# A change to a kernel

A Trainium2 kernel in Tile. Each change is traced through the code before it is run; then its result is given, and at the end why.

## The inputs

From the reference program:

~~~python
kernel_name = 'mk_hybrid_d1_jaxref_r8_52dbc0'
~~~

The reference program's inputs, by name, type and shape:

~~~text
L0_attn_a_x: float32 [4, 1024, 128]
L0_attn_a_Wq: float32 [128, 128]
L0_attn_a_Wk: float32 [128, 128]
L0_attn_a_Wv: float32 [128, 128]
L0_attn_a_Wo: float32 [128, 128]
L0_attn_b_ln_g: float32 [128]
L0_attn_b_ln_b: float32 [128]
L0_attn_b_W_in: float32 [128, 512]
L0_attn_b_conv_w: float32 [256, 4]
L0_attn_b_conv_b: float32 [256]
L0_attn_b_W_xp: float32 [256, 40]
L0_attn_b_W_dt: float32 [8, 256]
L0_attn_b_b_dt: float32 [256]
L0_attn_b_A_log: float32 [256, 16]
L0_attn_b_D_param: float32 [256]
L0_attn_b_W_out: float32 [256, 128]
L0_attn_b_res_scale: float32 [1]
L0_ffn_k0: bool [256, 512]
L0_ffn_k1: bool [512, 512]
L0_ffn_k2: bool [512, 128]
L0_ffn_s0: float32 []
L0_ffn_s1: float32 []
L0_ffn_s2: float32 []
~~~

## The kernel

This version passes the check below.

~~~python
from contextlib import ExitStack, contextmanager
from itertools import chain
import concourse.bass as bass
import concourse.tile as tile
from concourse import bass_utils, mybir
from concourse._compat import with_exitstack
F32 = mybir.dt.float32
BF16 = mybir.dt.bfloat16
I32 = mybir.dt.int32
U8 = mybir.dt.uint8
F32R = mybir.dt.float32r
AF = mybir.ActivationFunctionType
ALU = mybir.AluOpType
AX = mybir.AxisListType
PSUM = bass.MemoryType.PSUM
P = 128
B, T, C = 4, 1024, 128
NP = B // 2
R = 64
NT = T // R
H, HD = 16, 8
W = 32
SCALE = HD**-0.5
NEG = -1.0e30
EPS = 1e-5
FF = 512
E, N, DC, DR = 256, 16, 4, 8
NH = E // P
CH = 512
@with_exitstack
def hybrid_kernel(ctx: ExitStack, tc: tile.TileContext, x, Wq, Wk, Wv, Wo, ln_g, ln_b, W_in, conv_w,
                  conv_b, W_xp, W_dt, b_dt, A_log, D_param, W_out, res_scale, k0, k1, k2, s0, s1, s2, out):
    nc = tc.nc
    keep = []
    class InOrder:
        def __init__(self, engine):
            self.engine = engine
        def __getattr__(self, name):
            def issue(*args, **kwargs):
                ins = getattr(self.engine, name)(*args, **kwargs)
                return tc.keep_in_program_order(ins) if keep else ins
            return issue
    ve, te, sc, gp = (InOrder(e) for e in (nc.vector, nc.tensor, nc.scalar, nc.gpsimd))
    const = ctx.enter_context(tc.tile_pool(name="const", bufs=1))
    xpool = ctx.enter_context(tc.tile_pool(name="xpool", bufs=1))
    small = ctx.enter_context(tc.tile_pool(name="small", bufs=4))
    dram = ctx.enter_context(tc.tile_pool(name="dram", bufs=1, space=bass.MemoryType.DRAM))
    pools = []
    def bank(name):
        return pools[-1].tile([P, CH], F32, tag="ps", name=name)
    @contextmanager
    def banks(n):
        with tc.tile_pool(name=f"psum{len(pools)}", bufs=n, space=PSUM) as pool:
            pools.append(pool)
            yield
            pools.pop()
    xs = []
    for bp in range(NP):
        t = xpool.tile([P, NT, C], F32, tag=f"x{bp}", name=f"x{bp}")
        xs.append(t)
    def load_x(bp, cs, second):
        for c in cs:
            for b2 in range(2):
                (second if b2 else nc.sync).dma_start(
                    xs[bp][b2 * R : (b2 + 1) * R, 4 * c : 4 * c + 4, :],
                    x[2 * bp + b2].rearrange("(m r) c -> r m c", r=R)[:, 4 * c : 4 * c + 4, :],
                )
    ident = const.tile([P, P], F32, name="ident")
    prev_mask = const.tile([P, W], I32, name="prev_mask")
    own_t = const.tile([P, W], F32, name="own_t")
    prev_t = const.tile([P, W], F32, name="prev_t")
    k0s = const.tile([P, 2, FF], U8, name="k0s")
    k1s = const.tile([P, 4, FF], U8, name="k1s")
    k2s = const.tile([P, 4, C], U8, name="k2s")
    scal = const.tile([P, 4], F32, name="scal")
    def load_mlp():
        for t, k in ((k0s, k0), (k1s, k1), (k2s, k2)):
            nc.sync.dma_start(t, k.rearrange("(i p) f -> p i f", p=P))
        for i, s in enumerate((s0, s1, s2, res_scale)):
            nc.sync.dma_start(scal[:, i : i + 1], s.partition_broadcast(P))
    def tables():
        with tc.tile_pool(name="setup", bufs=1) as setup:
            row = setup.tile([P, P], I32, name="row")
            gp.iota(row, pattern=[[0, P]], base=0, channel_multiplier=1)
            col = setup.tile([P, P], I32, name="col")
            gp.iota(col, pattern=[[1, P]], base=0, channel_multiplier=0)
            ve.tensor_tensor(ident, row, col, ALU.is_equal)
            row31 = row
            ve.tensor_single_scalar(row31, row, 31, op=ALU.bitwise_and)
            ve.tensor_tensor(prev_mask, col[:, :W], row31[:, :W], ALU.is_gt)
            ve.tensor_tensor(own_t, col[:, :W], row31[:, :W], ALU.is_ge)
            ve.tensor_tensor(prev_t, row31[:, :W], col[:, :W], ALU.is_gt)
            ve.tensor_copy(spread_ids[:, 0], row31[:, :N])
            ve.tensor_copy(spread_ids[:, 1], col[:, N : 2 * N])
    spread_ids = const.tile([P, 2, N], I32, name="spread_ids")
    neg = const.tile([P, 1], F32, name="neg")
    nc.gpsimd.memset(neg, NEG)
    warm = const.tile([P, 1], F32, name="warm")
    minus_half = const.tile([P, 8], F32, name="minus_half")
    nc.gpsimd.memset(minus_half, -0.5)
    one_t = const.tile([P, 1], F32, name="one_t")
    nc.gpsimd.memset(one_t, 1.0)
    def ln_sums(src, name):
        n = src.shape[1]
        st = small.tile([P, n, 6], F32, tag="st", name=f"st_{name}")
        mv = small.tile([P, n, 2], F32, tag="mv", name=f"mv_{name}")
        for i in range(n):
            if i % 2 == 0:
                yield Piece(ve=0.9)
            ve.bn_stats(st[:, i, :], src[:, i, :])
            ve.bn_aggr(mv[:, i, :], st[:, i, :])
        return mv
    def ln_stats(src, name):
        n = src.shape[1]
        mv = yield from ln_sums(src, name)
        yield Piece(gp=1.7)
        rs = small.tile([P, 2, n], F32, tag="rs", name=f"rs_{name}")
        gp.tensor_scalar_add(rs[:, 0], mv[:, :, 1], EPS)
        gp.tensor_tensor(rs[:, 0], rs[:, 0], minus_half[:, :n], ALU.pow)
        gp.tensor_scalar_mul(rs[:, 1], mv[:, :, 0], -1.0)
        gp.tensor_mul(rs[:, 1], rs[:, 1], rs[:, 0])
        yield Piece()
        return rs
    def ln_apply(dst, src, scale, bias):
        for i in range(src.shape[1]):
            sc.activation(
                dst[:, i, :], src[:, i, :], AF.Identity, bias=bias[:, i : i + 1], scale=scale[:, i : i + 1]
            )
    def attention(actx):
        wp = actx.enter_context(tc.tile_pool(name="attw", bufs=1))
        ap2 = actx.enter_context(tc.tile_pool(name="att2", bufs=2))
        ap3 = actx.enter_context(tc.tile_pool(name="att3", bufs=3))
        pw = actx.enter_context(tc.tile_pool(name="attps", bufs=1, space=PSUM))
        pr = actx.enter_context(tc.tile_pool(name="attpr", bufs=5, space=PSUM))
        tiles = [(bp, m) for bp in range(NP) for m in range(NT)]
        HB = H // 2
        def spare(name):
            return pr.tile([P, CH], F32, tag="pr", name=name)
        kxs = [wp.tile([P, 4, HB, P], F32, name=f"kx{i}") for i in range(2)]
        VQ = W + 4
        vbs = [wp.tile([P, 16, 4, VQ], F32, name=f"vb{i}") for i in range(2)]
        wqkv = wp.tile([P, 3, C], F32, name="wqkv")
        woT = wp.tile([P, C], F32, name="woT")
        wsrc = ap3.tile([P, 4, C], F32, name="wsrc", tag="prod")
        load_x(0, (0,), nc.scalar)
        for i, w in enumerate((Wq, Wk, Wv, Wo)):
            (nc.sync if i % 2 else nc.scalar).dma_start(wsrc[:, i], w)
        sc.activation(warm, neg, AF.Exp)
        load_x(0, range(1, NT // 4), nc.sync)
        load_x(1, range(NT // 4), nc.sync)
        tables()
        def weights_in():
            wt = spare("wt")
            for i in range(4):
                te.transpose(wt[:, i * C : (i + 1) * C], wsrc[:, i], ident)
            sc.copy(wqkv.rearrange("p i c -> p (i c)"), wt[:, : 3 * C])
            sc.copy(woT, wt[:, 3 * C :])
        norms, sums = {}, {}
        def stats(cc, tiles_of=range(4)):
            bp, c = divmod(cc, NT // 4)
            if cc not in sums:
                sums[cc] = small.tile([P, 4, 2], F32, tag="mva", name=f"mva{cc}", bufs=2)
            mv = sums[cc]
            for i in tiles_of:
                st = small.tile([P, 6], F32, tag="sta", name=f"sta{cc}_{i}", bufs=2)
                ve.bn_stats(st, xs[bp][:, 4 * c + i, :])
                ve.bn_aggr(mv[:, i, :], st)
        def scales(cc):
            mv = sums.pop(cc)
            rs = norms[cc] = small.tile([P, 2, 4], F32, tag="rsa", name=f"rsa{cc}", bufs=2)
            gp.tensor_scalar_add(rs[:, 0], mv[:, :, 1], EPS)
            gp.tensor_tensor(rs[:, 0], rs[:, 0], minus_half[:, :4], ALU.pow)
            gp.tensor_scalar_mul(rs[:, 1], mv[:, :, 0], -1.0)
            gp.tensor_mul(rs[:, 1], rs[:, 1], rs[:, 0])
        gp.memset(kxs[0], 0.0)
        for cc in range(2):
            stats(cc)
            scales(cc)
        gp.memset(kxs[1], 0.0)
        for t in vbs:
            gp.memset(t, 0.0)
            for a in range(4):
                gp.memset(t[a * W : (a + 1) * W, :, :, W + a : W + a + 1], 1.0)
        kv = [ap2.tile([P, NT, 2 * C], F32, name=f"kv{bp}", tag="kv") for bp in range(NP)]
        vS = [ap2.tile([P, C, NT], F32, name=f"vS{bp}", tag="vS") for bp in range(NP)]
        prep = {}
        def prep_steps(cc):
            bp, c = divmod(cc, NT // 4)
            yield
            xn = ap2.tile([P, 4, C], F32, name=f"xn{cc}", tag="xn")
            rs = norms.pop(cc)
            for i in range(4):
                sc.activation(
                    xn[:, i, :], xs[bp][:, 4 * c + i, :], AF.Identity, bias=rs[:, 1, i : i + 1],
                    scale=rs[:, 0, i : i + 1],
                )
            yield
            tp = spare(f"tp{cc}")
            for i in range(4):
                te.transpose(tp[:, i * P : (i + 1) * P], xn[:, i, :], ident)
            yield
            xnT = ap2.tile([P, CH], F32, name=f"xnT{cc}", tag="xnT")
            sc.copy(xnT, tp)
            yield
            pq, pk = spare(f"pq{cc}"), spare(f"pk{cc}")
            te.matmul(pk, wqkv[:, 1, :], xnT, start=True, stop=True)
            te.matmul(pq, wqkv[:, 0, :], xnT, start=True, stop=True)
            def project(i):
                pn = spare(f"pn{cc}_{i}")
                te.matmul(
                    pn[:, : 3 * C], xnT[:, i * P : (i + 1) * P], wqkv.rearrange("p i c -> p (i c)"),
                    start=True, stop=True,
                )
                return pn
            qs = ap2.tile([P, 4, C], F32, name=f"qs{cc}", tag="qs")
            def keep_rows(i, pn):
                m = 4 * c + i
                sc.copy(qs[:, i], pn[:, :C])
                sc.copy(kv[bp][:, m], pn[:, C : 3 * C])
                sc.copy(vS[bp][:, :, m], pn[:, 2 * C : 3 * C])
            yield
            kT = ap2.tile([P, CH], F32, name=f"kT{cc}", tag="kT")
            sc.copy(kT, pk)
            kx = kxs[cc % 2]
            queues = ((nc.sync, nc.scalar, nc.gpsimd), (nc.sync, nc.gpsimd))[cc] if cc < 2 else (nc.sync,)
            for h in range(H):
                rows = slice(h * HD, (h + 1) * HD)
                queues[h % len(queues)].dma_start(
                    kx[rows, :, h % HB, :], kT[rows, :].rearrange("p (t x) -> p t x", t=4)
                )
            qT = ap2.tile([P, CH], F32, name=f"qT{cc}", tag="qT")
            sc.copy(qT, pq)
            for i0 in (0, 2):
                yield
                pn = project(i0), project(i0 + 1)
                yield
                keep_rows(i0, pn[0])
                keep_rows(i0 + 1, pn[1])
            vd = dram.tile([4, P, C], F32, name=f"vd{cc}")
            nc.sync.dma_start(vd.rearrange("t p c -> p t c"), kv[bp][:, 4 * c : 4 * c + 4, C:])
            vr = ap2.tile([P, 16, C], F32, name=f"vr{cc}", tag="vr")
            for a in range(4):
                nc.sync.dma_start(
                    vr[a * W : (a + 1) * W], vd.rearrange("t (g k) c -> k (t g) c", k=W)
                )
            prep[cc] = qT, kx, qs, vr
        S, E, prods, prodv, ew, psum, outs = ({} for _ in range(7))
        def scores(i):
            bp, m = tiles[i]
            qT, kx, _, _ = prep[i // 4]
            q0 = i % 4 * P
            before_tile = prep[(i - 1) // 4][1][:, (i - 1) % 4] if m else None
            ps = psum["s", i] = pw.tile([P, H, 2, W], F32, name=f"ps{i}", tag="ps")
            for g in range(4):
                rows = slice(g * W, (g + 1) * W)
                for hf in range(2):
                    ch = slice(hf * 64, hf * 64 + 64)
                    heads = slice(hf * HB, (hf + 1) * HB)
                    q = qT[ch, q0 + g * W : q0 + (g + 1) * W]
                    te.matmul(
                        ps[rows, heads, 0, :], q, kx[ch, i % 4, :, g * W : (g + 1) * W], start=True, stop=True
                    )
                    if g % 2:
                        before = kx[ch, i % 4, :, (g - 1) * W : g * W]
                    elif m:
                        before = before_tile[ch, :, (g + 1) * W : (g + 2) * W]
                    else:
                        continue
                    te.matmul(ps[rows, heads, 1, :], q, before, start=True, stop=True)
            S[i] = ap2.tile([P, H, W + NT - 1], F32, name=f"S{i}", tag="S")
        def keep_scores(i):
            sc.copy(S[i][:, :, :W], psum["s", i][:, :, 0, :])
        def product(i):
            bp, m = tiles[i]
            if m:
                prods[i] = ap3.tile([P, NT - 1, C], F32, name=f"prod{i}", tag="prod")
                gp.tensor_tensor(
                    prods[i][:, :m], kv[bp][:, :m, :C],
                    prep[i // 4][2][:, i % 4 : i % 4 + 1, :].to_broadcast([P, m, C]), ALU.mult,
                )
        def scores_before(i):
            bp, m = tiles[i]
            ps, s = psum.pop(("s", i)), S[i]
            if m:
                ve.copy_predicated(
                    s[:, :, :W], prev_mask.unsqueeze(1).to_broadcast([P, H, W]), ps[:, :, 1, :]
                )
            else:
                for g in range(4):
                    rows = slice(g * W, (g + 1) * W)
                    data = ps[rows, :, 1, :] if g % 2 else neg[rows].unsqueeze(2).to_broadcast([W, H, W])
                    ve.copy_predicated(
                        s[rows, :, :W], prev_mask[rows].unsqueeze(1).to_broadcast([W, H, W]), data
                    )
        def softmax_scores(i):
            bp, m = tiles[i]
            n = W + m
            s = S[i]
            if m:
                ve.tensor_reduce(
                    s[:, :, W:n].rearrange("p h m -> p m h"),
                    prods.pop(i)[:, :m].rearrange("p m (h d) -> p m h d", h=H), AX.X, ALU.add,
                )
            mx = pw.tile([P, H], F32, name=f"mx{i}", tag="mx")
            ve.tensor_reduce(mx, s[:, :, :n], AX.X, ALU.max)
            ve.tensor_tensor(s[:, :, :n], s[:, :, :n], mx.unsqueeze(2).to_broadcast([P, H, n]), ALU.subtract)
        def softmax_exp(i):
            m = tiles[i][1]
            e = ap3.tile([P, H * (W + NT - 1)], F32, name=f"E{i}", tag="E")
            E[i] = e[:, : H * W], e[:, H * W : H * (W + m)].rearrange("p (h m) -> p h m", h=H)
            s = S.pop(i)
            sc.activation(
                E[i][0].rearrange("p (h k) -> p h k", h=H), s[:, :, :W], AF.Exp, scale=SCALE
            )
            if m:
                sc.activation(E[i][1], s[:, :, W : W + m], AF.Exp, scale=SCALE)
        def strided_products(i):
            bp, m = tiles[i]
            if m:
                prodv[i] = ap3.tile([P, C, NT - 1], F32, name=f"prodv{i}", tag="prod")
                gp.tensor_tensor(
                    prodv[i][:, :, :m].rearrange("p (h d) m -> p h d m", h=H),
                    vS[bp][:, :, :m].rearrange("p (h d) m -> p h d m", h=H),
                    E[i][1].unsqueeze(2).to_broadcast([P, H, HD, m]), ALU.mult,
                )
        def strided(i):
            bp, m = tiles[i]
            sums_of = outs[i] = ap2.tile([P, 4, VQ], F32, name=f"or{i}", tag="or")
            if not m:
                gp.memset(sums_of, 0.0)
            else:
                ve.tensor_reduce(
                    sums_of[:, :, :W], prodv.pop(i)[:, :, :m].rearrange("p (j c) m -> p j c m", j=4), AX.X, ALU.add
                )
                ve.tensor_reduce(
                    sums_of[:, :, W:], E[i][1].rearrange("p (j a) m -> p j a m", j=4), AX.X, ALU.add
                )
        def weights(i):
            e = E[i][0]
            pt = psum["t", i] = spare(f"pt{i}")
            for j in range(4):
                te.transpose(pt[:, j * P : (j + 1) * P], e[:, j * P : (j + 1) * P], ident)
        def weights_own(i):
            eo = ap2.tile([P, 16, W], F32, name=f"eo{i}", tag="eo")
            pt3 = psum["t", i].rearrange("p (a q) -> p a q", q=W)
            ve.tensor_tensor(eo, pt3, own_t.unsqueeze(1).to_broadcast([P, 16, W]), ALU.mult)
            ep = ap2.tile([P, 16, W], F32, name=f"ep{i}", tag="ep")
            ew[i] = eo, ep
        def weights_all(i):
            sc.copy(ew[i][1].rearrange("p a q -> p (a q)"), psum.pop(("t", i)))
        def weights_before(i):
            eo, ep = ew[i]
            gp.tensor_sub(ep, ep, eo)
        def spread_values(cc, heads):
            vr = prep[cc][3]
            for a in heads:
                rows = slice(a * W, (a + 1) * W)
                src = vr[rows].rearrange("k g (j a d) -> k (g j) a d", j=4, d=HD)
                dst = vbs[cc % 2][rows].rearrange("k g j c -> k (g j) c")[:, :, :W]
                dst = dst.rearrange("k j (a d) -> k j a d", d=HD)
                sc.copy(dst[:, :, a], src[:, :, a])
        def values(i):
            bp, m = tiles[i]
            eo, ep = (t.rearrange("p (j g) q -> p j g q", g=4) for t in ew.pop(i))
            def value(g, j):
                k, g = divmod(4 * i + g, 16)
                return vbs[k % 2][:, g, j]
            pa = spare(f"pa{i}")[:, : 4 * VQ]
            psum["a", i] = pa.rearrange("p (j c) -> p j c", j=4)
            te.matmul(
                pa, ident, outs.pop(i).rearrange("p j c -> p (j c)"), start=True, stop=False, skip_group_check=True
            )
            for j in range(4):
                for g in range(4):
                    te.matmul(
                        pa[g * W : (g + 1) * W, j * VQ : (j + 1) * VQ], eo[:, j, g], value(g, j),
                        start=False, stop=False, skip_group_check=True,
                    )
            for j in range(4):
                for g in range(4):
                    if g % 2 or m:
                        te.matmul(
                            pa[g * W : (g + 1) * W, j * VQ : (j + 1) * VQ], ep[:, j, g], value(g - 1 if g % 2 else g - 3, j),
                            start=False, stop=j == 3, skip_group_check=True,
                        )
        def divide(i):
            pa = psum.pop(("a", i))
            rden = small.tile([P, 4, 4], F32, name=f"rden{i}", tag="rden", bufs=2)
            ve.reciprocal(rden, pa[:, :, W:])
            o = outs[i] = ap2.tile([P, C], F32, name=f"o{i}", tag="o")
            ve.tensor_tensor(
                o.rearrange("p (j a d) -> p j a d", j=4, a=4),
                pa[:, :, :W].rearrange("p j (a d) -> p j a d", a=4),
                rden.unsqueeze(3).to_broadcast([P, 4, 4, HD]), ALU.mult,
            )
        def turn_out(i):
            psum["o", i] = spare(f"po{i}")
            te.transpose(psum["o", i][:, :P], outs.pop(i), ident)
        def keep_out(i):
            outs[i] = ap2.tile([P, P], F32, name=f"oT{i}", tag="oT")
            sc.copy(outs[i], psum.pop(("o", i))[:, :P])
        def project_out(i):
            psum["y", i] = spare(f"py{i}")
            te.matmul(psum["y", i][:, :C], outs.pop(i), woT, start=True, stop=True)
        def residual(i):
            bp, m = tiles[i]
            ve.tensor_add(xs[bp][:, m, :], xs[bp][:, m, :], psum.pop(("y", i))[:, :C])
        LEAD = 7
        starts = {(cc if cc < 2 else 4 * cc) - LEAD: cc for cc in range(len(tiles) // 4)}
        preps = []
        last = len(tiles)
        for i in range(-LEAD, last + 5):
            def at(k, stage):
                if 0 <= i + k < last:
                    stage(i + k)
            if i == -LEAD:
                weights_in()
            if i == 0:
                load_mlp()
            at(-1, strided_products)
            at(1, product)
            at(-2, weights)
            at(0, scores_before)
            at(-4, divide)
            at(-2, strided)
            at(-2, weights_own)
            at(-2, weights_all)
            at(-2, weights_before)
            at(-5, project_out)
            at(-5, residual)
            at(1, scores)
            at(1, keep_scores)
            at(0, softmax_scores)
            at(0, softmax_exp)
            if i in starts:
                preps.append(prep_steps(starts[i]))
            for p in preps:
                next(p, None)
            at(-4, turn_out)
            at(-3, values)
            at(-4, keep_out)
            for p in preps:
                next(p, None)
            cc, step = divmod(i + LEAD, 4)
            if cc + 2 < last // 4:
                stats(cc + 2, range(step, step + 1))
                if step == 3:
                    scales(cc + 2)
            cc, step = divmod(i + 1, 4)
            if 0 <= cc < last // 4:
                spread_values(cc, range(step, step + 1))
    with ExitStack() as actx:
        keep.append(True)
        attention(actx)
        keep.clear()
    class Piece:
        def __init__(self, banks=0, evict=False, same=False, ready=None, urgent=False, **us):
            self.banks, self.us, self.evict, self.same, self.ready = banks, us, evict, same, ready
            self.urgent = urgent
        def hurries(self):
            return self.urgent() if callable(self.urgent) else self.urgent
    def fill(us, banks=1, ready=None, **more):
        return Piece(banks, pe=us, ready=ready, **more)
    def more(us):
        return Piece(pe=us, same=True)
    def urgent(**us):
        return Piece(urgent=True, **us)
    def evict(**us):
        return Piece(evict=True, **us)
    class Work:
        def __init__(self, pieces):
            self.pieces = pieces
            self.held = 0
            self.next = next(pieces, None)
        def run(self):
            self.held = self.next.banks + (0 if self.next.evict else self.held)
            self.next = next(self.pieces, None)
        def may(self):
            return self.next is not None and (self.next.ready is None or self.next.ready())
    def weave(*works):
        while any(w.next for w in works):
            for w in works:
                if w.may():
                    w.run()
    fw = ctx.enter_context(tc.tile_pool(name="ffnw", bufs=1))
    fx = ctx.enter_context(tc.tile_pool(name="ffnx", bufs=2))
    with tc.tile_pool(name="kload", bufs=1) as kl:
        sign = fw.tile([P, 2], F32, name="sign")
        below = fw.tile([P, 2], F32, name="below")
        ve.tensor_single_scalar(sign, scal[:, 0:2], 0.0, op=ALU.is_gt)
        ve.tensor_single_scalar(below, scal[:, 0:2], 0.0, op=ALU.is_lt)
        ve.tensor_sub(sign, sign, below)
        total = fw.tile([P, 1], F32, name="total")
        ve.tensor_mul(below, scal[:, 0:2], sign)
        ve.tensor_scalar_mul(below, below, 2.0)
        ve.tensor_mul(total, below[:, 0:1], below[:, 1:2])
        ve.tensor_mul(total, total, scal[:, 2:3])
        twice = fw.tile([P, 2], F32, name="twice")
        ve.tensor_scalar_mul(twice, sign, 2.0)
        w0 = fw.tile([P, FF], F32R, name="w0")
        diff = kl.tile([P, FF], F32, name="diff")
        ve.tensor_sub(diff, k0s[:, 0], k0s[:, 1])
        ve.tensor_scalar_mul(w0, diff, twice[:, 0:1])
        w1 = fw.tile([P, 4, FF], F32R, name="w1")
        ve.tensor_scalar(w1, k1s, twice[:, 1:2], sign[:, 1:2], ALU.mult, ALU.subtract)
        w2 = fw.tile([P, 4, C], F32R, name="w2")
        ve.tensor_scalar(w2, k2s, 2.0, -1.0, ALU.mult, ALU.add)
    fed = set()
    CT = NT // 4
    HALF = CT // 2
    h1_free = [True]
    def mlp(u, tiles, split, pool, lane, own=None):
        nt = tiles.shape[1]
        cols = nt * C
        parts = 2 if split else 1
        kind = F32R if split else F32
        def wt(w):
            return w if split else w.bitcast(F32)
        def empty(dst, src, relu):
            if relu:
                sc.activation(dst[:, 0], src, AF.Relu)
            else:
                sc.copy(dst[:, 0], src)
            if split:
                high = dst[:, 0].bitcast(F32)
                if relu:
                    ve.scalar_tensor_tensor(dst[:, 1], src, 0.0, high, ALU.max, ALU.subtract)
                else:
                    ve.tensor_sub(dst[:, 1], src, high)
        stats = yield from ln_stats(tiles, f"f{u}")
        yield Piece(sc=1.7)
        xn = fx.tile([P, nt, C], F32, name=f"fxn{u}", tag=f"fxn{lane}", bufs=1)
        ln_apply(xn, tiles, stats[:, 0], stats[:, 1])
        yield fill(1.2)
        tp = bank(f"ftp{u}")[:, :cols]
        for i in range(nt):
            te.transpose(tp[:, i * P : (i + 1) * P], xn[:, i, :], ident)
        yield evict(sc=0.6, ve=0.7 if split else 0)
        xnT = pool.tile([P, 2, cols], kind, name=f"fxnT{u}", tag=f"fxnT{lane}")
        empty(xnT, tp, False)
        for f0 in (0, 2):
            yield fill(1.0 if split else 1.8, 2, ready=(lambda: own or h1_free[0]) if f0 == 0 else None)
            if f0 == 0:
                if own:
                    h1 = own(u)
                else:
                    h1 = pool.tile([P, 4, 2, cols], kind, name=f"h1{u}", tag="h1")
                    h1 = [h1[:, f] for f in range(4)]
                    h1_free[0] = False
                h2 = pool.tile([P, 4, cols], F32, name=f"h2{u}", tag=f"h2{lane}")
            pf = [bank(f"pf{u}_{f0 + f}")[:, :cols] for f in range(2)]
            for f in range(2):
                w = wt(w0[:, (f0 + f) * P : (f0 + f + 1) * P])
                for s in range(parts):
                    te.matmul(pf[f], w, xnT[:, s], start=s == 0, stop=s == parts - 1)
            yield evict(sc=1.2, ve=1.4 if split else 0)
            for f in range(2):
                empty(h1[f0 + f], pf[f], True)
        for f0 in (0, 2):
            yield fill(2.0 if split else 1.8, 2)
            pg = [bank(f"pg{u}_{f0 + f}")[:, :cols] for f in range(2)]
            for f in range(2):
                for i in range(4):
                    if (i == 0 and f) or (i == 2 and not split):
                        yield more(2.0 if split else 1.8)
                    w = wt(w1[:, i, (f0 + f) * P : (f0 + f + 1) * P])
                    for s in range(parts):
                        te.matmul(pg[f], w, h1[i][:, s], start=i + s == 0, stop=i == 3 and s == parts - 1)
            yield evict(sc=1.2)
            for f in range(2):
                sc.activation(h2[:, f0 + f], pg[f], AF.Relu)
        if not own:
            h1_free[0] = True
        for i in range(nt):
            if i == 0:
                yield fill(2.0)
                po = bank(f"pfo{u}")[:, :cols]
            elif i == 2:
                yield more(2.0)
            for f in range(4):
                te.matmul(
                    po[:, i * C : (i + 1) * C], h2[:, f, i * P : (i + 1) * P], w2[:, f].bitcast(F32),
                    start=f == 0, stop=f == 3,
                )
        yield evict(ve=0.75)
        xc = tiles.rearrange("p m c -> p (m c)")
        ve.scalar_tensor_tensor(xc, po, total, xc, ALU.mult, ALU.add)
    def early(bp, c, *args):
        yield from mlp(f"a{bp}_{c}", xs[bp][:, 4 * c : 4 * c + 4, :], True, *args)
        fed.add(("a", bp, c))
    def late(bp, c, *args):
        f = c // HALF
        yield Piece(ready=lambda: all(("o", b, f) in fed for b in (2 * bp, 2 * bp + 1)), same=True)
        tiles = xs[bp][:, 4 * c : 4 * c + 4, :]
        yield from mlp(f"b{bp}_{c}", tiles, True, *args)
        for b2 in range(2):
            nc.sync.dma_start(
                out[2 * bp + b2].rearrange("(m r) c -> r m c", r=R)[:, 4 * c : 4 * c + 4, :],
                tiles[b2 * R : (b2 + 1) * R],
            )
    def late_batch(b, groups, *args):
        yield Piece(ready=lambda: ("o", b, 1) in fed, same=True)
        g = slice(groups[0], groups[-1] + 1)
        tiles = own_x[b][:, g]
        yield from mlp(f"c{b}_{groups[0]}", tiles, True, *args)
        nc.sync.dma_start(out[b, T // 2 :].rearrange("(g p) c -> p g c", p=P)[:, g], tiles)
    mw = ctx.enter_context(tc.tile_pool(name="mamw", bufs=1))
    mn = ctx.enter_context(tc.tile_pool(name="mamn", bufs=2))
    f1 = ctx.enter_context(tc.tile_pool(name="ffn1", bufs=1))
    def vec(name, src, n):
        t = mw.tile([P, n], F32, name=name)
        nc.gpsimd.dma_start(t, src.rearrange("(h p) -> p h", p=P))
        return t
    g_t, b_t = vec("ln_g", ln_g, 1), vec("ln_b", ln_b, 1)
    cb_t, bdt_t, dp_t = vec("cb", conv_b, NH), vec("bdt", b_dt, NH), vec("dp", D_param, NH)
    w_in = mw.tile([P, 2 * E], F32, name="w_in")
    nc.sync.dma_start(w_in, W_in)
    w_xp = mw.tile([P, NH, 6 * N + DR], F32, name="w_xp")
    xp = W_xp.rearrange("(h p) r -> p h r", p=P)
    for i in range(3):
        nc.gpsimd.dma_start(w_xp[:, :, 2 * N * i : 2 * N * (i + 1)], xp[:, :, DR:])
    nc.gpsimd.dma_start(w_xp[:, :, 6 * N :], xp[:, :, :DR])
    w_dt = mw.tile([6 * N + DR, E], F32, name="w_dt")
    nc.gpsimd.dma_start(w_dt[6 * N :, :], W_dt)
    a_t = mw.tile([P, NH, N], F32, name="a_t")
    nc.gpsimd.dma_start(a_t, A_log.rearrange("(h p) n -> p h n", p=P))
    sc.activation(a_t, a_t, AF.Exp)
    ve.tensor_scalar_mul(a_t, a_t, -1.0)
    w_out = mw.tile([P, NH, C], F32, name="w_out")
    nc.sync.dma_start(w_out, W_out.rearrange("(h p) c -> p h c", p=P))
    gp.tensor_scalar_mul(w_out, w_out, scal[:, 3:4])
    w_conv = mw.tile([P, DC, E], F32, name="w_conv")
    with tc.tile_pool(name="cload", bufs=1) as cl:
        taps = cl.tile([P, E, DC], F32, name="taps")
        nc.sync.dma_start(taps, conv_w.partition_broadcast(P))
        ve.tensor_mul(
            w_conv, w_in[:, :E].unsqueeze(1).to_broadcast([P, DC, E]), taps.rearrange("p e k -> p k e")
        )
    skip_d = mw.tile([P, NH, P], F32, name="skip_d")
    for h in range(NH):
        gp.tensor_scalar_mul(skip_d[:, h], ident, dp_t[:, h : h + 1])
    carry = [mw.tile([P, NH, N], F32, name=f"carry{b2}") for b2 in range(2)]
    spread = mw.tile([P, N, P], BF16, name="spread")
    parts_in_order = [(b, f) for bp in range(NP) for f in range(2) for b in (2 * bp, 2 * bp + 1)]
    order_of = {k: i for i, k in enumerate(parts_in_order)}
    PAIRS = N // 2
    units = [(b, f, h, j) for b, f in parts_in_order for h in range(NH) for j in range(PAIRS)]
    PER = NH * PAIRS
    mamba_in, mamba_pre, prepared = {}, {}, set()
    now = [0]
    def mamba_norm(bp, c):
        u = f"{bp}_{c}"
        f = c // HALF
        tiles = xs[bp][:, 4 * c : 4 * c + 4, :]
        before = order_of[2 * bp, f] - 4
        yield Piece(
            same=True, ready=lambda: ("a", bp, c) in fed and (before < 0 or (*parts_in_order[before + 1], 0) in prepared)
        )
        mv = yield from ln_sums(tiles, f"z{u}")
        yield Piece(gp=2.2)
        rs = small.tile([P, 5, 4], F32, tag="rs2", name=f"rs_z{u}", bufs=2)
        gp.tensor_scalar_add(rs[:, 0], mv[:, :, 1], EPS)
        gp.tensor_scalar(rs[:, 1], mv[:, :, 1], 1.0 + EPS, EPS * EPS, ALU.mult, ALU.add)
        both = rs[:, 0:2].rearrange("p a n -> p (a n)")
        gp.tensor_tensor(both, both, minus_half, ALU.pow)
        gp.tensor_scalar_mul(rs[:, 4], mv[:, :, 0], -1.0)
        gp.tensor_mul(rs[:, 2:4], rs[:, 0:2], rs[:, 4:5].to_broadcast([P, 2, 4]))
        gp.tensor_scalar_add(rs[:, 0], rs[:, 0], 1.0)
        yield Piece()
        yield Piece(sc=1.7)
        xn = fx.tile([P, 4, C], F32, name=f"mxn{u}", tag="mxn", bufs=1)
        ln_apply(xn, tiles, rs[:, 1], rs[:, 3])
        if c % HALF == 0:
            to = mamba_in[bp, f] = mn.tile([P, 2, DC - 1 + CH], F32, name=f"mxnT{bp}_{f}", tag="mxnT")
            if f:
                gp.tensor_copy(to[:, :, : DC - 1], mamba_in[bp, 0][:, :, CH:])
            else:
                gp.memset(to[:, :, : DC - 1], 0.0)
        yield fill(1.2)
        tp = bank(f"mtp{u}")
        for i in range(4):
            te.transpose(tp[:, i * P : (i + 1) * P], xn[:, i, :], ident)
        yield Piece(sc=1.7, same=True)
        ln_apply(tiles, tiles, rs[:, 0], rs[:, 2])
        yield evict(sc=0.6)
        t0 = DC - 1 + c % HALF * 4 * R
        sc.activation(
            mamba_in[bp, f][:, :, t0 : t0 + 4 * R].rearrange("p b (m r) -> p m b r", r=R),
            tp.rearrange("p (m b r) -> p m b r", b=2, r=R), AF.Identity, bias=b_t, scale=g_t,
        )
        fed.add(("n", bp, c))
    def gate_of(v, gate, xnT):
        yield fill(1.8, 2)
        pz = [bank(f"pz{v}_{h}") for h in range(NH)]
        for h in range(NH):
            te.matmul(pz[h], w_in[:, E + h * P : E + (h + 1) * P], xnT[:, DC - 1 :], start=True, stop=True)
        yield evict(sc=3.8)
        for h in range(NH):
            sc.activation(gate[:, h], pz[h], AF.Silu)
    def mamba_pre_half(b, f):
        bp, b2, place = b // 2, b % 2, order_of[b, f]
        yield Piece(
            ready=lambda: all(("n", bp, c) in fed for c in range(f * HALF, (f + 1) * HALF))
            and (place < 4 or ("o", *parts_in_order[place - 4]) in fed),
            same=True,
        )
        v = f"{b}_{f}"
        xnT = mamba_in[bp, f][:, b2, :]
        gate = m2.tile([P, NH, CH], F32, name=f"gate{v}", tag="gate", bufs=4)
        if place:
            yield from gate_of(v, gate, xnT)
        yield Piece(same=True, ready=lambda: place < 3 or now[0] >= (place - 2) * PER + 3)
        def late():
            return now[0] >= (place - 1) * PER + 3
        u2 = m2.tile([P, NH, CH], F32, name=f"u2{v}", tag="u2", bufs=3)
        for h in range(NH):
            for k in range(DC):
                if h + k == 0:
                    yield fill(1.8, 2, urgent=late)
                    pc = [bank(f"pc{v}_{h}") for h in range(NH)]
                elif k % 2 == 0:
                    yield Piece(pe=1.8, urgent=late)
                te.matmul(
                    pc[h], w_conv[:, k, h * P : (h + 1) * P], xnT[:, k : k + CH], start=k == 0, stop=k == DC - 1
                )
        yield evict(sc=3.9)
        for h in range(NH):
            sc.activation(u2[:, h], pc[h], AF.Silu, bias=cb_t[:, h : h + 1])
        yield Piece(same=True, ready=lambda: place < 2 or late())
        dt = m2.tile([P, NH, CH], F32, name=f"dt{v}", tag="dt")
        du = m2.tile([P, NH, CH], F32, name=f"du{v}", tag="du")
        bc = m2.tile([6 * N, CH], BF16, name=f"bc{v}", tag="bc")
        bd = dram.tile([N, CH], F32, name=f"bd{v}")
        dtl = m1.tile([6 * N + DR, CH], F32, name=f"dtl{v}", tag="dtl")
        mamba_pre[b, f] = gate, u2, dt, du, bc, bd
        yield urgent()
        yield fill(1.8, urgent=True)
        px = bank(f"px{v}")
        for h in range(NH):
            te.matmul(px[: 6 * N + DR], w_xp[:, h], u2[:, h], start=h == 0, stop=h == NH - 1)
        yield evict(sc=1.2, ve=1.4)
        ve.tensor_copy(bc, px[: 6 * N])
        res = dtl
        ve.tensor_sub(res[: 4 * N], px[: 4 * N], bc[: 4 * N])
        sc.copy(dtl[6 * N :], px[6 * N : 6 * N + DR])
        w = m1.tile([P, NH, CH], F32, name=f"w{v}", tag="w")
        sc.copy(w[:N, 0], px[:N])
        nc.sync.dma_start(bd, w[:N, 0])
        yield fill(1.8, 2, urgent=True)
        pd = [bank(f"pd{v}_{h}") for h in range(NH)]
        for h in range(NH):
            te.matmul(pd[h], w_dt[6 * N :, h * P : (h + 1) * P], dtl[6 * N :], start=True, stop=True)
        sc.copy(bc[: 4 * N], res[: 4 * N])
        e = m1.tile([P, NH, CH], F32, name=f"e{v}", tag="e")
        for h in range(NH):
            yield Piece(-1, urgent=True, sc=1.3) if h else Piece(1, evict=True, sc=1.3)
            sc.activation(e[:, h], pd[h], AF.Abs, bias=bdt_t[:, h : h + 1])
            sc.activation(dt[:, h], pd[h], AF.Relu, bias=bdt_t[:, h : h + 1])
        yield urgent(sc=1.1, ve=0.7)
        ve.tensor_sub(res[: 2 * N], res[: 2 * N], bc[: 2 * N])
        sc.activation(e, e, AF.Exp, scale=-1.0)
        yield urgent(sc=1.7)
        sc.activation(w, e, AF.Identity, bias=one_t)
        sc.copy(bc[: 2 * N], res[: 2 * N])
        yield urgent(ve=1.6)
        for h in range(NH):
            ve.scalar_tensor_tensor(e[:, h], w[:, h], 1.0, e[:, h], ALU.subtract, ALU.subtract)
        yield urgent(sc=3.7, gp=1.3)
        gp.tensor_sub(dt[:, 0], dt[:, 0], e[:, 0])
        sc.activation(w, w, AF.Ln)
        yield urgent(gp=1.3)
        gp.tensor_sub(dt[:, 1], dt[:, 1], e[:, 1])
        for h in range(NH):
            yield urgent(gp=1.3)
            gp.tensor_add(dt[:, h], dt[:, h], w[:, h])
            yield urgent(gp=1.3)
            gp.tensor_mul(du[:, h], dt[:, h], u2[:, h])
            prepared.add((b, f, h))
        if not place:
            yield from gate_of(v, gate, xnT)
    def mamba_out(bp, f):
        pair = [(2 * bp + b2, f) for b2 in range(2)]
        yield Piece(ready=lambda: all(("g", *k) in fed for k in pair), same=True)
        for q in range(HALF):
            yield fill(2.2)
            po = bank(f"pmo{bp}_{f}{q}")
            for b2 in range(2):
                if b2:
                    yield more(2.2)
                gate = mamba_pre[pair[b2]][0]
                for i in range(4):
                    t0 = (4 * q + i) * R
                    for h in range(NH):
                        te.matmul(
                            po[b2 * R : (b2 + 1) * R, i * C : (i + 1) * C], gate[:, h, t0 : t0 + R], w_out[:, h],
                            start=h == 0, stop=h == NH - 1,
                        )
            yield evict(ve=0.75)
            c = f * HALF + q
            xc = xs[bp][:, 4 * c : 4 * c + 4, :].rearrange("p m c -> p (m c)")
            ve.tensor_add(xc, xc, po)
        fed.update(("o", *k) for k in pair)
    own_x = {}
    def mamba_out_own(b):
        yield Piece(ready=lambda: ("g", b, 1) in fed, same=True)
        gate = mamba_pre[b, 1][0]
        rows = slice((b % 2) * R, (b % 2 + 1) * R)
        own_x[b] = fx.tile([P, 4, C], F32, name=f"ox{b}", tag="mxn", bufs=1)
        yield fill(1.7)
        po = bank(f"pmo{b}_own")
        for g in range(4):
            if g == 2:
                yield more(1.7)
            cols = slice(g * C, (g + 1) * C)
            for h in range(NH):
                te.matmul(
                    po[:, cols], gate[:, h, g * P : (g + 1) * P], w_out[:, h], start=h == 0, stop=False,
                    skip_group_check=True,
                )
            for k in range(2):
                te.matmul(
                    po[k * R : (k + 1) * R, cols], ident[rows, rows], xs[b // 2][rows, NT // 2 + 2 * g + k, :],
                    start=False, stop=True, skip_group_check=True,
                )
        yield evict(sc=0.6)
        sc.copy(own_x[b].rearrange("p g c -> p (g c)"), po)
        fed.add(("o", b, 1))
    def scans(wide, ready):
        bss, dbs, das, hss = {}, {}, {}, {}
        py = {}
        last = len(units) - 1
        def load_b(i):
            if i <= last:
                b, f, h, j = units[i]
                ready(b, f, h)
                bss[i] = m2.tile([P, 2, CH], F32, name=f"bs{i}", tag="bs", bufs=3)
                nc.sync.dma_start(bss[i], mamba_pre[b, f][5][2 * j : 2 * j + 2, :].partition_broadcast(P))
        def drive(i):
            if i <= last:
                b, f, h, _ = units[i]
                dbs[i] = m2.tile([P, 2, CH], F32, name=f"db{i}", tag="db", bufs=3)
                gp.tensor_tensor(
                    dbs[i], mamba_pre[b, f][3][:, h].unsqueeze(1).to_broadcast([P, 2, CH]), bss.pop(i), ALU.mult
                )
        def decay(i, k):
            if i <= last:
                b, f, h, j = units[i]
                n = 2 * j + k
                das[i, k] = wide.tile([P, CH], F32, name=f"da{i}_{k}", tag="da", bufs=2)
                sc.activation(das[i, k], mamba_pre[b, f][2][:, h], AF.Exp, scale=a_t[:, h, n : n + 1])
        def fold(i):
            if 0 <= i <= last:
                gp.tensor_add(hss[i][:, 0], hss[i][:, 0], hss[i][:, 1])
        def total(i):
            if not 0 <= i <= last:
                return
            b, f, h, j = units[i]
            if j == 0:
                py[b, f, h] = wide.tile([P, CH], F32, name=f"pys{b}_{f}{h}", tag="pys")
                te.matmul(py[b, f, h], skip_d[:, h], mamba_pre[b, f][1][:, h], start=True, stop=False)
            te.matmul(py[b, f, h], ident, hss.pop(i)[:, 0], start=False, stop=j == PAIRS - 1)
        def gated(i):
            if not 0 <= i <= last:
                return
            b, f, h, j = units[i]
            if j == PAIRS - 1:
                gate = mamba_pre[b, f][0]
                ve.tensor_mul(gate[:, h], gate[:, h], py.pop((b, f, h)))
                if h == NH - 1:
                    fed.add(("g", b, f))
        for i in range(3):
            load_b(i)
        for i in range(2):
            drive(i)
        for k in range(2):
            decay(0, k)
        for i, (b, f, h, j) in enumerate(units):
            now[0] = i
            load_b(i + 3)
            fold(i - 1)
            drive(i + 2)
            pc = wide.tile([P, 2, CH], F32, name=f"pcc{i}", tag="pcc")
            for k in range(2):
                te.matmul(
                    pc[:, k], spread[: 6 * N, 2 * j + k, :], mamba_pre[b, f][4], start=True, stop=True
                )
            hs = m2.tile([P, 2, CH], F32, name=f"hs{i}", tag="hs")
            db = dbs.pop(i)
            for k in range(2):
                n = 2 * j + k
                first = carry[b % 2][:, h, n : n + 1] if f else 0.0
                ve.tensor_tensor_scan(hs[:, k], das.pop((i, k)), db[:, k], first, ALU.mult, ALU.add)
            decay(i + 1, 0)
            evictions()
            pieces()
            if f == 0:
                sc.copy(carry[b % 2][:, h, 2 * j : 2 * j + 2].unsqueeze(2), hs[:, :, CH - 1 :])
            decay(i + 1, 1)
            gated(i - 3)
            hss[i] = m2.tile([P, 2, CH], F32, name=f"hc{i}", tag="hc", bufs=4)
            ve.tensor_tensor(hss[i], hs, pc, ALU.mult)
            total(i - 2)
            evictions()
            pieces()
        fold(last)
        for i in (last - 1, last):
            gated(i - 1)
            total(i)
        gated(last)
    SPARE = 3
    RATES = {"pe": 2.9, "ve": 1.2, "sc": 2.4, "gp": 1.2}
    works = []
    owed = dict.fromkeys(RATES, 0.0)
    def issue(w):
        for k, us in w.next.us.items():
            owed[k] -= us
        w.run()
    def evictions():
        for w in works:
            while w.next is not None and w.next.evict:
                issue(w)
    def pieces(forced=False):
        for k, rate in RATES.items():
            owed[k] = min(max(owed[k], -2 * rate) + (0 if forced else rate / 2), rate / 2)
        left = SPARE - sum(w.held for w in works)
        for w in works:
            moved = False
            while w.may() and not w.next.evict and w.next.banks <= left:
                if moved and not w.next.same:
                    break
                if not (forced or w.next.hurries()) and any(us and owed[k] <= 0 for k, us in w.next.us.items()):
                    break
                left -= w.next.banks
                issue(w)
                moved = True
            if forced and moved:
                break
    def ready(*part):
        while part not in prepared:
            evictions()
            pieces(forced=True)
    def stream(*kinds):
        for k in kinds:
            yield from k
    work = ExitStack()
    m1 = work.enter_context(tc.tile_pool(name="mam1", bufs=1))
    m2 = work.enter_context(tc.tile_pool(name="mam2", bufs=2))
    def in_scan_buffers(u):
        return [m2.tile([P, 2, CH], F32R, name=f"h1{u}_{f}", tag="hc", bufs=4) for f in range(4)]
    first_half = range(HALF)
    second_half = range(HALF, CT)
    lanes = [
        Work(stream(
            early(0, lane, f1, lane, *[in_scan_buffers] * lane),
            early(0, 2 + lane, f1, lane),
            early(1, lane, f1, lane),
            early(1, 2 + lane, f1, lane),
            *(late(0, 2 * q + lane, f1, lane) for q in range(CT // 2)),
            late(1, lane, f1, lane),
            *(late_batch(B - 2, range(4), f1, lane) for _ in range(lane, 1)),
        ))
        for lane in range(2)
    ]
    with banks(8):
        first = [
            Work(stream(*(mamba_norm(0, c) for c in first_half))),
            Work(mamba_pre_half(*parts_in_order[0])),
        ]
        turn = 0
        while (*parts_in_order[0], 0) not in prepared:
            turn += 1
            if turn == 12:
                ve.tensor_tensor(
                    spread,
                    spread_ids[:, 0].unsqueeze(2).to_broadcast([P, N, P]),
                    spread_ids[:, 1].unsqueeze(2).to_broadcast([P, N, P]),
                    ALU.is_equal,
                )
            wanted = first[-1].may() and "pe" in first[-1].next.us
            for w in first + ([] if wanted else lanes):
                if w.may():
                    w.run()
        for w in lanes:
            while w.next.evict or w.held:
                w.run()
    with banks(SPARE), tc.tile_pool(name="wide", bufs=1, space=PSUM) as wide:
        keep.append(True)
        works.extend([
            first[-1],
            Work(stream(*(mamba_pre_half(*k) for k in parts_in_order[1:]))),
            Work(stream(*(mamba_norm(0, c) for c in second_half), *(mamba_norm(1, c) for c in range(CT)))),
            Work(stream(mamba_out(0, 0), mamba_out(0, 1), mamba_out(1, 0), mamba_out_own(B - 2))),
            *lanes,
        ])
        scans(wide, ready)
        while any(w.next for w in works):
            evictions()
            pieces(forced=True)
        keep.clear()
    with banks(8):
        weave(Work(mamba_out_own(B - 1)))
        work.close()
        with tc.tile_pool(name="ffn_last", bufs=1) as pool:
            def own(u):
                return [pool.tile([P, 2, 2 * C], F32R, name=f"h1{u}_{f}", tag=f"h1{u}_{f}") for f in range(4)]
            weave(*(Work(late_batch(B - 1, range(2 * k, 2 * k + 2), pool, k, own)) for k in range(2)))
_INS = ["L0_attn_a_x", "L0_attn_a_Wq", "L0_attn_a_Wk", "L0_attn_a_Wv", "L0_attn_a_Wo",
        "L0_attn_b_ln_g", "L0_attn_b_ln_b", "L0_attn_b_W_in", "L0_attn_b_conv_w", "L0_attn_b_conv_b",
        "L0_attn_b_W_xp", "L0_attn_b_W_dt", "L0_attn_b_b_dt", "L0_attn_b_A_log", "L0_attn_b_D_param",
        "L0_attn_b_W_out", "L0_attn_b_res_scale", "L0_ffn_k0", "L0_ffn_k1", "L0_ffn_k2",
        "L0_ffn_s0", "L0_ffn_s1", "L0_ffn_s2"]
def kernel(**inputs):
    import numpy as np
    import concourse.bacc as bacc
    nc = bacc.Bacc("TRN2", target_bir_lowering=False, num_devices=1)
    arrays, args = {}, []
    for name in _INS:
        a = np.ascontiguousarray(inputs[name])
        if a.ndim == 0:
            a = a.reshape(1)
        arrays[f"in_{name}_dram"] = a
        args.append(nc.dram_tensor(f"in_{name}_dram", a.shape, mybir.dt.from_np(a.dtype), kind="ExternalInput").ap())
    args.append(nc.dram_tensor("out_0_dram", (B, T, C), F32, kind="ExternalOutput").ap())
    with tile.TileContext(nc) as tc:
        hybrid_kernel(tc, *args)
    r = bass_utils.run_bass_kernel_spmd(nc, [arrays], core_ids=[0])
    return r.results[0]["out_0_dram"]
~~~

## The check

Each version is built for the chip and then run in the instruction-level simulator with its race detector on. The run must end, and the outputs must be finite and agree with the reference within bounds. A version can fail by a data race, a semaphore race, a deadlock, NaN or inf, wrong values, a read of memory that it has not written, or a refusal by the build. The simulator fills memory that was never written with NaN and refuses most reads of bytes that still belong to an earlier tile. Tile gives a tile its slot at its first write; tiles of one tag take their slots in the order in which the code first writes them, while other ready work may be reordered; a deadlock over slots is found when the kernel is built.

## Change 1, to the kernel above

~~~diff
--- before.py
+++ after.py
@@ -100,10 +100,27 @@
     nc.gpsimd.memset(minus_half, -0.5)
     one_t = const.tile([P, 1], F32, name="one_t")
     nc.gpsimd.memset(one_t, 1.0)
+    among_scans = [False]
     def ln_sums(src, name):
         n = src.shape[1]
         st = small.tile([P, n, 6], F32, tag="st", name=f"st_{name}")
         mv = small.tile([P, n, 2], F32, tag="mv", name=f"mv_{name}")
+        if among_scans[0]:
+            waste = fx.tile([P, C], F32, tag="waste", name=f"waste_{name}", bufs=1)
+            for i in range(n):
+                if i % 2 == 0:
+                    yield Piece(sc=0.9)
+                sc.activation(waste, src[:, i, :], AF.Identity, accum_out=mv[:, i, 0:1])
+            yield Piece(gp=0.2)
+            gp.tensor_scalar_mul(st[:, :, 0], mv[:, :, 0], -1.0 / C)
+            yield Piece()
+            for i in range(n):
+                if i % 2 == 0:
+                    yield Piece(sc=0.9)
+                sc.activation(waste, src[:, i, :], AF.Square, bias=st[:, i, 0:1], accum_out=mv[:, i, 1:2])
+            yield Piece(gp=0.2)
+            gp.tensor_scalar_mul(mv, mv, 1.0 / C)
+            return mv
         for i in range(n):
             if i % 2 == 0:
                 yield Piece(ve=0.9)
@@ -992,7 +1009,9 @@
             Work(stream(mamba_out(0, 0), mamba_out(0, 1), mamba_out(1, 0), mamba_out_own(B - 2))),
             *lanes,
         ])
+        among_scans[0] = True
         scans(wide, ready)
+        among_scans[0] = False
         while any(w.next for w in works):
             evictions()
             pieces(forced=True)
~~~

### Trace

1. The diff, hunk by hunk.
- Hunk 1a adds the flag `among_scans = [False]`.
- Hunk 1b adds a branch in `ln_sums`. It allocates `waste` ([P, C] fp32, pool `fx`, tag "waste", bufs=1). It runs n ScalarE Identity activations with `accum_out=mv[:, i, 0:1]`, one GpSimd write of `st[:, :, 0]`, n Square activations with `bias=st[:, i, 0:1]` and `accum_out=mv[:, i, 1:2]`, and a GpSimd scaling of `mv`. Tags "st" and "mv" are in `small` (bufs=4). No PSUM bank is touched.
- Hunk 2 sets the flag around `scans(wide, ready)`.

2. Names. `fx` and `Piece` are defined before any generator runs `ln_sums`. The flag is read once per call, at the `if`, so a call begun under the scans stays in the new branch after the flag drops. This check closes.

3. Which calls take the branch. `Work.__init__` runs each generator to its first yield before the flag is set. After that, these calls can begin under the scans:
- `mamba_norm(0, 2..3)` and `mamba_norm(1, 0..3)`
- the later `early` calls
- `late`, and possibly `late_batch(B - 2)`

All of them have n = 4. The two final `late_batch(B - 1)` calls (n = 2) come after the flag is False. Up to three works (the norm stream and two lanes) can be inside `ln_sums` together.

4. Values for n = 4.
- Trips i = 0..3 write mv[:, i, 0] = Σx over 128 columns.
- GpSimd writes st[:, i, 0] = −Σx/128 = −mean.
- The Trainium skill, "ScalarE: Activation LUTs", gives out = func(scale·in + bias), so Square yields (x − mean)² and mv[:, i, 1] is its sum.
- The scaling by 1/128 gives mean and population variance, in the columns the callers read as `mv[:, :, 0]` and `mv[:, :, 1]`.

The two-pass form has no cancellation, and the variance is non-negative, so `pow` of var + EPS is finite. That the accumulator output starts fresh per instruction is not stated in the Trainium skill. Each instruction has its own destination element, and the forecast takes the ordinary per-instruction sum.

5. Unwritten bytes. `st[:, i, 0:1]` is written by the GpSimd op before Square reads it, and columns 1..5 of `st` are never read. The op `tensor_scalar_mul(mv, mv, 1.0 / C)` reads all 4×2 elements, and both columns have been written by then. `waste` is only written. No NaN fill is read.

6. Legality and order. All operands are fp32 in SBUF, so GpSimd touches no PSUM. The bias is a [P, 1] pointer. The ScalarE-to-GpSimd-to-ScalarE edges are tile dependencies for which Tile generates the semaphores. Neighbouring ScalarE instructions are Exp, Silu, Ln and copies, and a table switch costs only time. Space grows by 128 × 4 = 512 bytes per partition. The total cannot be formed reliably across the scoped pools, so a small chance of refusal for space remains.

7. The "waste" slot. There is one slot, each call makes a new tile under the tag, and the tile lives across yields. The traced sequence of one call A is:
- yield, then id0 and id1
- yield, then id2 and id3
- yield, then the GpSimd write
- two yields, then sq0 and sq1
- yield, then sq2 and sq3
- yield, then the final scaling

A's slot is released only after sq3. Can another call B write its own `waste` between A's id0 and A's sq3 in trace order?

8. Order on ScalarE. During the scans `keep.append(True)` is in force, so each `sc.activation` passes through `tc.keep_in_program_order(ins)`. The body of that call is not printed. By its name and use, it holds ScalarE's instructions in traced order. If B's id0 is traced before A's sq3, B's id0 needs the slot that A's sq3 frees, while A's sq3 is held behind B's id0. That is a cycle.

9. Does the interleaving occur? In `pieces`, each work issues one piece per call: `if moved and not w.next.same: break`. None of the new pieces has `same=True`. A call therefore spans at least seven `pieces()` calls, about four scan units, and longer when `owed["sc"] <= 0` holds it. No `ready` guard such as `h1_free` protects "waste". The new pieces have `banks=0`, so `left` never holds them back.

10. Lanes against each other. Both lanes run the same stream. They are offset by the `h1_free` guard, which lane 0 releases after the `pg` loop.
- Lane 0 then runs `po`, its evict, and starts its next `ln_sums` within about three pieces.
- Lane 1 at that point has about ten or more pieces of pf, pg and po to run.

Once staggered, the two lanes can miss each other. At the start of `late(0, 0)` and `late(0, 1)`, however, both have f = 0 and both wait on the same condition: `("o", b, f) in fed` for b in (0, 1). `mamba_out(0, 0)` sets both keys at once in `fed.update`. That needs ("g", 1, 0), reached near unit 35 of 128. Each lane has at most three `early` calls left at the start of the scans. If both are finished by then, both lanes are parked on that piece.

11. That release by hand.
- Call k: lane 0 issues the ready piece, which creates waste_fb0_0 and stops at `Piece(sc=0.9)`. Lane 1 does likewise with waste_fb0_1.
- A later call with `owed["sc"] > 0`: lane 0 writes id0 and id1. `owed` is capped at 1.2, so after 0.9 it can still be 0.3, and lane 1 writes its id0 in the same call.
- If lane 1 is held instead, lane 0's `Piece(gp=0.2)` and its empty `Piece()` spend no ScalarE budget, so lane 1 gets its turn then, before lane 0's sq0.

The same pairing recurs at `late(0, 2)` and `late(0, 3)`, both f = 1, released together by `mamba_out(0, 1)` near unit 67, and again at `late(1, 0)` and `late(1, 1)` near unit 99. Independently, `mamba_norm` waits on ("a", bp, c), which a lane sets just as it begins its next `early` call's `ln_sums`, so those two also start together. Overlap is certain somewhere in the trace.

12. The tags "st" and "mv" have four slots for at most three concurrent calls, so they add no cycle of their own.

13. Weighing. Values, legality and first writes close in steps 4 to 6. The single "waste" slot is shared by interleaved calls whose ScalarE writes are held in traced order, and this gives a cycle over the slot that does not depend on run-time timing. It ranks first and is met when the kernel is built. A refusal for space is only a remote alternative. The forecast is a deadlock.

Verdict before the run: it deadlocks (chance of passing: 7 in 100).

### Result

The version deadlocked.

~~~text
DeadlockException: Deadlock detected!
Tile waste_fa1_3_4888 (needed by I-4913, InstActivation from kernel.py::40) is waiting for a slot of tag 'waste' of pool 'ffnx' (bufs=1); all of that tag's slots are held by waste_fa1_2_4638.
Tile bs21_5031 (needed by I-5032, InstDMACopy from kernel.py::854) is waiting for a slot of tag 'bs' of pool 'mam2' (bufs=3); all of that tag's slots are held by bs18_4943, bs19_4978, bs20_5005.
If the tiles on a line above must be live at the same time, raise bufs= for their tag or give some of them another tag.
  line 1043, in kernel: with tile.TileContext(nc) as tc:
~~~

## Trying a fix

Steps 7 to 9 found this fault. `waste_fa1_2_4638` (lane 0) holds the one slot that `waste_fa1_3_4888` (lane 1) needs, on the `early(1, 2 + lane)` pair, sooner than step 11's. The `bs21_5031` line likely follows from the blocked engines. Each stream needs its own slot.

~~~diff
--- before.py
+++ after.py
@@ -102,10 +102,10 @@
     nc.gpsimd.memset(one_t, 1.0)
     among_scans = [False]
-    def ln_sums(src, name):
+    def ln_sums(src, name, waste_tag):
         n = src.shape[1]
         st = small.tile([P, n, 6], F32, tag="st", name=f"st_{name}")
         mv = small.tile([P, n, 2], F32, tag="mv", name=f"mv_{name}")
         if among_scans[0]:
-            waste = fx.tile([P, C], F32, tag="waste", name=f"waste_{name}", bufs=1)
+            waste = fx.tile([P, C], F32, tag=waste_tag, name=f"waste_{name}", bufs=1)
             for i in range(n):
                 if i % 2 == 0:
@@ -128,7 +128,7 @@
             ve.bn_aggr(mv[:, i, :], st[:, i, :])
         return mv
-    def ln_stats(src, name):
+    def ln_stats(src, name, waste_tag):
         n = src.shape[1]
-        mv = yield from ln_sums(src, name)
+        mv = yield from ln_sums(src, name, waste_tag)
         yield Piece(gp=1.7)
         rs = small.tile([P, 2, n], F32, tag="rs", name=f"rs_{name}")
@@ -545,5 +545,5 @@
                 else:
                     ve.tensor_sub(dst[:, 1], src, high)
-        stats = yield from ln_stats(tiles, f"f{u}")
+        stats = yield from ln_stats(tiles, f"f{u}", f"fxn{lane}")
         yield Piece(sc=1.7)
         xn = fx.tile([P, nt, C], F32, name=f"fxn{u}", tag=f"fxn{lane}", bufs=1)
@@ -674,5 +674,5 @@
             same=True, ready=lambda: ("a", bp, c) in fed and (before < 0 or (*parts_in_order[before + 1], 0) in prepared)
         )
-        mv = yield from ln_sums(tiles, f"z{u}")
+        mv = yield from ln_sums(tiles, f"z{u}", "mxn")
         yield Piece(gp=2.2)
         rs = small.tile([P, 5, 4], F32, tag="rs2", name=f"rs_z{u}", bufs=2)
~~~

Each stream now borrows its own tag, `fxn0`, `fxn1` or `mxn`. Its earlier `xn` is last read by transposes traced before the next `waste`, and `waste` ends before the next `xn`. `own_x[2]` takes `mxn` after the last norm. The larger slots already exist, so space falls by 512 bytes per partition, where `bufs=3` would add 1024. The remaining risk is a value or scheduling fault hidden by the first deadlock, chiefly in the accumulator outputs. Chance of passing: 85 in 100.

The patched version passed the check.

The pass bears out that one shared slot was the fault, and it shows no second fault behind the first in the simulator. It settles nothing about the chip. The patch cures the fault and keeps the ScalarE sums. "Each stream needs its own slot" is one way: three slots of one tag would also cover the three streams. The reused tags add a wait for the stream's earlier `xn`, whose reads are traced before it.

## Why change 1 failed

A slot is freed only after its tile's last access, so where the tiles' first writes and last accesses are all on one engine held in traced order, interleaved lifetimes under one tag need as many slots as there are live tiles. The message gives the slot wait, and the loop in `pieces` gives the interleaving; that ScalarE is held in traced order rests on `keep_in_program_order`, whose body is not printed. Before the change `ln_sums` used only "st" and "mv", with four slots for three streams, and `xn` had a tag per stream.

On a chip. The build stops while the instructions are being ordered, so no program exists and nothing reaches a chip.

The trace in hindsight. Steps 7 to 9 decided it: one slot, lifetimes across the five yields between id0 and sq3, ScalarE held in traced order. Step 10's "Both lanes run the same stream" is not exact: lane 1's first `early` call uses `in_scan_buffers` and so passes the `h1_free` guard, and only lane 0 runs `late_batch(B - 2, ...)`.

The pair was mislocated. Step 10 allowed that the lanes "can miss each other" and placed the overlap at `late(0, 0)`/`late(0, 1)`, near unit 35. The message names two `early` calls, and its bs21 is the load that `load_b(i + 3)` makes at unit 18. It says nothing of the `late` pairings. Step 11's `mamba_norm` pairing omits the `prepared` condition that also gates bp = 1.

Step 8 rested on the unprinted `keep_in_program_order`. The pass of the patched version agrees with the fresh `accum_out` of step 4, in the simulator only, and shows no "st"/"mv" cycle, as step 12 held. It does not test the 512 bytes of step 6, since the patched version drops the "waste" tag and places the tile in slots that exist already.

To carry over. When a change allocates a tagged tile inside a generator that yields while holding it, count how many interleaved works can be inside that span at once and compare with `bufs`. Where the writing engine is kept in program order and also makes the tiles' last accesses, one more live tile than slots is a cycle.
